# A change to a kernel

A Trainium2 kernel in raw Bass for eight cores. Each change is traced through the code before it is run; then its result is given, and at the end why.

## The inputs

From the reference program:

~~~python
kernel_name = 'mk_prb_d1_jaxref_2048_d1a537'
def setup_inputs(seed: int = 0):
    np.random.seed(seed)
    _w = jnp.asarray
    def _L0_attn_setup():
        import jax, jax.numpy as jnp
        import numpy as np
        HEADS = 16
        DIM_HEAD = 128
        key = jax.random.key(seed)
        k1, k2, k3 = jax.random.split(key, 3)
        B, N, D = (2, 2048, 2048)
        dim_inner = HEADS * DIM_HEAD
        x = jax.random.normal(k1, (B, N, D), dtype=jnp.float32)
        w_qkv = jax.random.normal(k2, (D, 3 * dim_inner), dtype=jnp.float32) * D ** (-0.5)
        w_out = jax.random.normal(k3, (dim_inner, D), dtype=jnp.float32) * dim_inner ** (-0.5)
        return {'x': x, 'w_qkv': w_qkv, 'w_out': w_out}
    _L0_attn_in = _L0_attn_setup()
    def _L0_ffn_setup():
        import jax, jax.numpy as jnp
        import numpy as np
        B, S, D, H = (4, 2048, 2048, 8192)
        def fwht(x):
            orig_shape = x.shape
            n = orig_shape[-1]
            x = x.reshape(-1, n)
            h = 1
            while h < n:
                xb = x.reshape(-1, n // (2 * h), 2, h)
                a = xb[:, :, 0, :]
                b = xb[:, :, 1, :]
                x = jnp.stack([a + b, a - b], axis=2).reshape(-1, n)
                h *= 2
            scale = jnp.asarray(1.0 / np.sqrt(n), dtype=x.dtype)
            return (x * scale).reshape(orig_shape)
        key = jax.random.key(seed)
        kx, k1, k2, k3 = jax.random.split(key, 4)
        x = jax.random.normal(kx, (B, S, D), dtype=jnp.float32)
        W1 = jax.random.normal(k1, (H, D), dtype=jnp.float32) * (1.0 / np.sqrt(D))
        W2 = jax.random.normal(k2, (D, H), dtype=jnp.float32) * (1.0 / np.sqrt(H))
        W3 = jax.random.normal(k3, (H, D), dtype=jnp.float32) * (1.0 / np.sqrt(D))
        return {'x': x, 'W1': W1, 'W2': W2, 'W3': W3}
    _L0_ffn_in = _L0_ffn_setup()
    _d = {
        "L0_attn_x": _L0_attn_in["x"],
        "L0_attn_w_qkv": _L0_attn_in["w_qkv"],
        "L0_attn_w_out": _L0_attn_in["w_out"],
        "L0_ffn_W1": _L0_ffn_in["W1"],
        "L0_ffn_W2": _L0_ffn_in["W2"],
        "L0_ffn_W3": _L0_ffn_in["W3"],
    }
    _x0 = _d["L0_attn_x"]
    _d["L0_attn_x"] = jax.random.normal(jax.random.fold_in(jax.random.key(seed), 1), (4, 4096, 2048), dtype=_x0.dtype)
    del _x0
    return _d
~~~

## The kernel

This version passes the check below. Parts that the changes do not touch are left out, as marked.

~~~python
import numpy as np
import ml_dtypes
import concourse.bass as bass
import concourse.mybir as mybir
from concourse.bass_utils import run_bass_kernel_spmd
from contextlib import ExitStack
F32 = mybir.dt.float32
BF16 = mybir.dt.bfloat16
AF = mybir.ActivationFunctionType
ALU = mybir.AluOpType
AX = mybir.AxisListType
D = 2048
SEQ = 4096
OWN = 2048
NH = 16
DH = 128
FH = 8192
NDC = 16
NU = 64
SCALE_Q = 1.0 / float(np.sqrt(128.0))
NEG = -1.0e30
def _popcount_and(n):
    i = np.arange(n)
    pc = np.zeros((n, n), dtype=np.int64)
    a = i[:, None] & i[None, :]
    while np.any(a):
        pc += a & 1
        a >>= 1
    return pc
def _hadamard(n):
    return np.where(_popcount_and(n) % 2 == 0, 1.0, -1.0).astype(np.float32)
def _h64_i2():
    h64 = _hadamard(64)
    m = np.zeros((128, 128), dtype=np.float32)
    for r2 in range(2):
        m[r2::2, r2::2] = h64
    return m
def _own(j, p):
    return 2 * p + j
def _order(j):
    out = []
    for g in range(8):
        a, b = 2 * g, 2 * g + 1
        out += [_own(1 - j, a), _own(j, a), _own(j, b), _own(1 - j, b)]
    return out
def _own_at(p):
    return 4 * (p // 2) + 1 + p % 2
def _amask(j):
    order = _order(j)
    m = np.zeros((128, 2, 256), dtype=np.float32)
    for i in range(2):
        qpos = 128 * _own(j, i) + np.arange(128)[:, None]
        kpos = np.concatenate([128 * t + np.arange(128) for t in order[2 * i:2 * i + 2]])
        m[:, i, :] = np.where(kpos[None, :] <= qpos, 0.0, NEG)
    return m.astype(ml_dtypes.bfloat16)
class Names:
    pass
def build_program():
    nc = bass.Bass("TRN2", target_bir_lowering=False)
    d = Names()
    def ext(name, shape, dt=F32, kind="ExternalInput"):
        return nc.dram_tensor(name, shape, dt, kind=kind).ap()
    d.xf = ext("xf", [SEQ, D])
    d.wq = ext("wq", [4, 128, NDC, 512])
    d.wk = ext("wk", [4, 128, NDC, 512])
    d.wv = ext("wv", [4, 128, NDC, 512])
    d.wout = ext("wout", [D, D])
    d.w13 = ext("w13", [NU, 128, 2 * D])
    d.w2 = ext("w2", [NU, 128, 4, 512])
    d.amask = ext("amask", [128, 2, 256], BF16)
    d.h128 = ext("h128", [128, 128])
    d.h64 = ext("h64", [128, 128])
    d.identf = ext("identf", [128, 128])
    d.out = ext("out", [OWN, D], F32, "ExternalOutput")
    d.WOB = ext("WOB", [D, D], BF16, "Internal")
    d.KS = ext("KS", [D, SEQ], BF16, "Internal")
    d.VS = ext("VS", [NH, 128, 32, DH], BF16, "Internal")
    d.QS = ext("QS", [4, 128, NH, 512], BF16, "Internal")
    d.XNT = ext("XNT", [4, 128, NDC, 512], BF16, "Internal")
    d.AS = ext("AS", [NH, 128, OWN], BF16, "Internal")
    d.W13S = ext("W13S", [NU, 128, 2 * D], BF16, "Internal")
    d.W2S = ext("W2S", [NU, 128, D], BF16, "Internal")
    with ExitStack() as es:
        d.cIdB = es.enter_context(nc.sbuf_tensor("cIdB", [128, 128], BF16)).ap()
        d.cIdF = es.enter_context(nc.sbuf_tensor("cIdF", [128, 128], F32)).ap()
        d.cH128 = es.enter_context(nc.sbuf_tensor("cH128", [128, 128], BF16)).ap()
        d.cH64 = es.enter_context(nc.sbuf_tensor("cH64", [128, 128], BF16)).ap()
        d.cEps = es.enter_context(nc.sbuf_tensor("cEps", [128, 1], F32)).ap()
        d.cst = nc.alloc_semaphore("cst")
        d.cstf = nc.alloc_semaphore("cstf")
        d.ceps = nc.alloc_semaphore("ceps")
        d.cwo = nc.alloc_semaphore("cwo")
        d.cw13 = nc.alloc_semaphore("cw13")
        d.unit = nc.alloc_semaphore("unit")
        blk = es.enter_context(nc.Block())
        _setup(nc, blk, d)
        p1_end = _projections(nc, blk, d)
        p3_end = _attention(nc, blk, d, p1_end)
        _ffn(nc, blk, d, p3_end)
    return nc
def _setup(nc, blk, d):
    def gpsimd(g):
        g.dma_start(out=d.cIdB[:], in_=d.identf[:]).then_inc(d.cst, 16)
        g.dma_start(out=d.cH128[:], in_=d.h128[:]).then_inc(d.cst, 16)
        g.dma_start(out=d.cH64[:], in_=d.h64[:]).then_inc(d.cst, 16)
    def sync(s):
        s.dma_start(out=d.cIdF[:], in_=d.identf[:]).then_inc(d.cstf, 16)
    def vector(v):
        v.memset(d.cEps[:], 1.0e-5).then_inc(d.ceps, 1)
    blk.gpsimd(gpsimd)
    blk.sync(sync)
    blk.vector(vector)
def _projections(nc, blk, d):
    with ExitStack() as es:
        def sb(name, shape, dt):
            return es.enter_context(nc.sbuf_tensor(name, shape, dt)).ap()
        sWk = sb("sWk", [128, 4, NDC, 512], BF16)
        sWv = sb("sWv", [128, 4, NDC, 512], BF16)
        sXT = sb("sXT", [128, 2, NDC, 512], BF16)
        sX = sb("sX", [128, 2, D], F32)
        sXn = sb("sXn", [128, 2, D], BF16)
        sStat = sb("sStat", [128, 2, 8], F32)
        sKev = sb("sKev", [128, 4, 512], BF16)
        sVst = sb("sVst", [128, 2, 4, 4, DH], BF16)
        sW2ld = sb("sW2ld", [128, 4, 512], BF16)
        sW2ev = sb("sW2ev", [128, 4, 512], BF16)
        pT = [es.enter_context(nc.psum_tensor(f"pT{i}", [128, 1024], BF16)).ap() for i in range(2)]
        pMM = [es.enter_context(nc.psum_tensor(f"pMM{i}", [128, 512], F32)).ap() for i in range(4)]
        pSA = [es.enter_context(nc.psum_tensor(f"pSA{i}", [128, 512], F32)).ap() for i in range(2)]
        S = nc.alloc_semaphore
        wvl = [S(f"p1_wvl{i}") for i in range(4)]
        wkl = [S(f"p1_wkl{i}") for i in range(4)]
        wql = [S(f"p1_wql{i}") for i in range(4)]
        xld = [S("p1_xld0"), S("p1_xld1")]
        xql = [S("p1_xql0"), S("p1_xql1")]
        xnst = S("p1_xnst")
        w2l = S("p1_w2l")
        w2st = S("p1_w2st")
        kst = [S(f"p1_kst{i}") for i in range(4)]
        vst = [S(f"p1_vst{i}") for i in range(2)]
        vLn = S("p1_vLn")
        vXt = S("p1_vXt")
        vV = S("p1_vV")
        aSq = S("p1_aSq")
        aSd = S("p1_aSd")
        aK = S("p1_aK")
        aA2 = S("p1_aA2")
        tT = S("p1_tT")
        tV = S("p1_tV")
        tK = S("p1_tK")
        tA = S("p1_tA")
        LN = 6
        groups = []
        for g in range(8):
            if g < 7:
                for b in range(4):
                    groups += [("v", g, b, i) for i in range(4)]
                    groups += [("k", g, b, i) for i in range(4)]
            else:
                groups += [("k", g, b, i) for b in range(4) for i in range(4)]
                groups += [("v", g, b, i) for b in range(4) for i in range(4)]
        NKV = len(groups)
        groups += [("q", l, b, i) for l in range(4) for b in range(4) for i in range(4)]
        NG = len(groups)
        v_before = [sum(x[0] == "v" for x in groups[:n]) for n in range(NG + 1)]
        k_before = [n - v_before[n] for n in range(NG + 1)]
        def bank_free(e, n):
            if n >= 4:
                if groups[n - 4][0] == "v":
                    e.wait_ge(vV, v_before[n - 4] + 1)
                else:
                    e.wait_ge(aK, k_before[n - 4] + 1)
        tile_after = {32 * g + 8 * b + 7: 4 * (g + 1) + b for g in range(7) for b in range(4)}
        w2_after = {32 + 3 * a: a for a in range(NU)}
        def tensor(e):
            e.wait_ge(d.cst, 48)
            def ln_tile(t):
                b = t % 2
                e.wait_ge(vLn, LN * (t + 1))
                for k in range(2):
                    n = 2 * t + k
                    if n >= 2:
                        e.wait_ge(vXt, n - 1)
                    for q in range(8):
                        dc = 8 * k + q
                        ins = e.transpose(pT[n % 2][:, 128 * q:128 * (q + 1)],
                                          sXn[:, b, 128 * dc:128 * (dc + 1)], d.cIdB[:])
                    ins.then_inc(tT, 1)
            def w2_unit(a):
                e.wait_ge(w2l, 16 * (a + 1))
                for k in range(4):
                    n = 4 * a + k
                    if n >= 2:
                        e.wait_ge(aA2, n - 1)
                    e.matmul(pSA[n % 2][:], d.cH128[:], sW2ld[:, k, :], start=True,
                             stop=True).then_inc(tA, 1)
            for t in range(4):
                ln_tile(t)
            for n, (kind, g, b, i) in enumerate(groups):
                p = pMM[n % 4]
                bank_free(e, n)
                if kind == "v":
                    if g == 0 and i == 0:
                        e.wait_ge(wvl[b], 16)
                    e.wait_ge(vXt, 2 * (4 * g + i + 1))
                    for dc in range(NDC):
                        ins = e.matmul(p[:], sXT[:, g % 2, dc, 128 * i:128 * (i + 1)],
                                       sWv[:, b, dc, :], start=(dc == 0), stop=(dc == NDC - 1))
                    ins.then_inc(tV, 1)
                elif kind == "k":
                    if g == 0 and i == 0:
                        e.wait_ge(wkl[b], 16)
                    e.wait_ge(vXt, 2 * (4 * g + 4))
                    for dc in range(NDC):
                        ins = e.matmul(p[:], sWk[:, b, dc, 128 * i:128 * (i + 1)],
                                       sXT[:, g % 2, dc, :], start=(dc == 0), stop=(dc == NDC - 1))
                    ins.then_inc(tK, 1)
                else:
                    if g == 0 and i == 0:
                        e.wait_ge(wql[b], 16)
                    if b == 0 and i == 0:
                        e.wait_ge(xql[g % 2], 16 * (g // 2 + 1))
                    for dc in range(NDC):
                        ins = e.matmul(p[:], sWk[:, b, dc, 128 * i:128 * (i + 1)],
                                       sXT[:, g % 2, dc, :], start=(dc == 0), stop=(dc == NDC - 1))
                    ins.then_inc(tK, 1)
                if n in tile_after:
                    ln_tile(tile_after[n])
                if n in w2_after:
                    w2_unit(w2_after[n])
        def vector(e):
            e.wait_ge(d.ceps, 1)
            def ln_tile(t):
                b = t % 2
                st = sStat[:, b, :]
                e.wait_ge(xld[b], 16 * (t // 2 + 1))
                if t >= 2:
                    e.wait_ge(aSd, t - 1)
                e.reduce_sum(st[:, 0:1], sX[:, b, :], axis=AX.X).then_inc(vLn, 1)
                e.wait_ge(vLn, LN * t + 1)
                e.tensor_scalar_mul(st[:, 1:2], st[:, 0:1], 1.0 / D).then_inc(vLn, 1)
                e.wait_ge(vLn, LN * t + 2)
                e.tensor_mul(st[:, 4:5], st[:, 1:2], st[:, 1:2]).then_inc(vLn, 1)
                e.wait_ge(aSq, t + 1)
                e.wait_ge(vLn, LN * t + 3)
                e.scalar_tensor_tensor(out=st[:, 3:4], in0=st[:, 2:3], scalar=1.0 / D,
                                       in1=st[:, 4:5], op0=ALU.mult,
                                       op1=ALU.subtract).then_inc(vLn, 1)
                e.wait_ge(aSd, t + 1)
                e.reciprocal(st[:, 6:7], st[:, 5:6]).then_inc(vLn, 1)
                e.wait_ge(vLn, LN * t + 5)
                e.tensor_scalar(out=sXn[:, b, :], in0=sX[:, b, :], scalar1=st[:, 1:2],
                                scalar2=st[:, 6:7], op0=ALU.subtract,
                                op1=ALU.mult).then_inc(vLn, 1)
                g, i = t // 4, t % 4
                if g >= 2 and i == 0:
                    e.wait_ge(tK, 16 * (g - 1))
                    e.wait_ge(tV, 16 * (g - 1))
                    e.wait_ge(xnst, 16 * (g - 1))
                for k in range(2):
                    n = 2 * t + k
                    e.wait_ge(tT, n + 1)
                    e.tensor_copy(out=sXT[:, g % 2, 8 * k:8 * (k + 1), 128 * i:128 * (i + 1)],
                                  in_=pT[n % 2][:].rearrange("p (a b) -> p a b", a=8)
                                  ).then_inc(vXt, 1)
            for t in range(4):
                ln_tile(t)
            for n, (kind, g, b, i) in enumerate(groups[:NKV]):
                if kind == "v":
                    m = v_before[n]
                    slot = (m // 4) % 2
                    e.wait_ge(tV, m + 1)
                    if i == 0 and m >= 8:
                        e.wait_ge(vst[slot], 64 * (m // 8))
                    e.tensor_copy(out=sVst[:, slot, :, i, :],
                                  in_=pMM[n % 4][:].rearrange("p (h r) -> p h r", h=4)
                                  ).then_inc(vV, 1)
                if n in tile_after:
                    ln_tile(tile_after[n])
        def scalar(e):
            e.wait_ge(d.ceps, 1)
            def ln_tile(t):
                b = t % 2
                st = sStat[:, b, :]
                e.wait_ge(xld[b], 16 * (t // 2 + 1))
                if t >= 2:
                    e.wait_ge(tT, 2 * (t - 1))
                    e.wait_ge(vLn, LN * (t - 1))
                e.activation(out=sXn[:, b, :], in_=sX[:, b, :], func=AF.Square,
                             accum_out=st[:, 2:3]).then_inc(aSq, 1)
                e.wait_ge(vLn, LN * t + 4)
                e.activation(out=st[:, 5:6], in_=st[:, 3:4], func=AF.Sqrt,
                             bias=d.cEps[:, 0:1]).then_inc(aSd, 1)
            def w2_unit(a):
                if a > 0:
                    e.wait_ge(w2st, 16 * a)
                for k in range(4):
                    n = 4 * a + k
                    e.wait_ge(tA, n + 1)
                    e.activation(out=sW2ev[:, k, :], in_=pSA[n % 2][:], func=AF.Identity,
                                 scale=SCALE_Q).then_inc(aA2, 1)
            for t in range(4):
                ln_tile(t)
            for n, (kind, g, b, i) in enumerate(groups):
                if kind != "v":
                    m = k_before[n]
                    e.wait_ge(tK, m + 1)
                    if m >= 4:
                        e.wait_ge(kst[m % 4], 16 * (m // 4))
                    e.activation(out=sKev[:, m % 4, :], in_=pMM[n % 4][:], func=AF.Identity,
                                 scale=SCALE_Q if kind == "q" else 1.0).then_inc(aK, 1)
                if n in tile_after:
                    ln_tile(tile_after[n])
                if n in w2_after:
                    w2_unit(w2_after[n])
        def sync(e):
            def x_load(t):
                if t >= 2:
                    e.wait_ge(vLn, LN * (t - 1))
                e.dma_start(out=sX[:, t % 2, :],
                            in_=d.xf[128 * t:128 * (t + 1), :]).then_inc(xld[t % 2], 16)
            def xn_store(g):
                e.wait_ge(vXt, 8 * (g + 1))
                e.dma_start(out=d.XNT[g // 2, :, :, 256 * (g % 2):256 * (g % 2 + 1)],
                            in_=sXT[:, g % 2, :, 128:384]).then_inc(xnst, 16)
            def w2_store(a):
                e.wait_ge(aA2, 4 * (a + 1))
                e.dma_start(out=d.W2S[:, 2 * a:2 * a + 2, :], in_=sW2ev[:]).then_inc(w2st, 16)
            def q_load(l):
                if l == 0:
                    e.wait_ge(xnst, 128)
                    e.wait_ge(tV, 112)
                    e.wait_ge(tK, 112)
                elif l == 1:
                    e.wait_ge(tV, 128)
                    e.wait_ge(tK, 128)
                else:
                    e.wait_ge(tK, 128 + 16 * (l - 1))
                e.dma_start(out=sXT[:, l % 2, :, :],
                            in_=d.XNT[l, :, :, :]).then_inc(xql[l % 2], 16)
            for t in range(4):
                x_load(t)
            for n, (kind, g, b, i) in enumerate(groups):
                if n < NKV and n % 32 == 0:
                    xn_store(g)
                if n < NKV and n % 8 == 0 and g < 7:
                    x_load(4 * (g + 1) + n % 32 // 8)
                if n == NKV - 16:
                    q_load(0)
                if n >= NKV and (n - NKV) % 16 == 0 and g < 3:
                    q_load(g + 1)
                if kind == "v":
                    m = v_before[n]
                    if i == 3:
                        e.wait_ge(vV, m + 1)
                        for hq in range(4):
                            e.dma_start(out=d.VS[4 * b + hq, :, 4 * g:4 * (g + 1), :],
                                        in_=sVst[:, (m // 4) % 2, hq, :, :]
                                        ).then_inc(vst[(m // 4) % 2], 16)
                else:
                    m = k_before[n]
                    c = 4 * b + i
                    e.wait_ge(aK, m + 1)
                    if kind == "k":
                        e.dma_start(out=d.KS[128 * c:128 * (c + 1), 512 * g:512 * (g + 1)],
                                    in_=sKev[:, m % 4, :]).then_inc(kst[m % 4], 16)
                    else:
                        e.dma_start(out=d.QS[g, :, c, :],
                                    in_=sKev[:, m % 4, :]).then_inc(kst[m % 4], 16)
                if n in w2_after:
                    w2_store(w2_after[n])
        def gpsimd(e):
            for b in range(4):
                e.dma_start(out=sWv[:, b, :, :], in_=d.wv[b, :, :, :]).then_inc(wvl[b], 16)
                e.dma_start(out=sWk[:, b, :, :], in_=d.wk[b, :, :, :]).then_inc(wkl[b], 16)
            for a in range(NU):
                if a > 0:
                    e.wait_ge(tA, 4 * a)
                else:
                    e.wait_ge(wkl[3], 16)
                e.dma_start(out=sW2ld[:], in_=d.w2[a, :, :]).then_inc(w2l, 16)
            for b in range(4):
                e.wait_ge(tK, 112 + 4 * (b + 1))
                e.dma_start(out=sWk[:, b, :, :], in_=d.wq[b, :, :, :]).then_inc(wql[b], 16)
            e.wait_ge(wql[3], 16)
            e.dma_start(out=d.WOB[:, :], in_=d.wout[:, :]).then_inc(d.cwo, 16)
            for u in range(16):
                e.wait_ge(tK, 128 + 4 * u)
                e.dma_start(out=d.W13S[u, :, :], in_=d.w13[u, :, :]).then_inc(d.cw13, 16)
        blk.tensor(tensor)
        blk.vector(vector)
        blk.scalar(scalar)
        blk.sync(sync)
        blk.gpsimd(gpsimd)
        def end(e):
            e.wait_ge(tK, 192)
            e.wait_ge(tV, 128)
            e.wait_ge(tA, 256)
            e.wait_ge(vXt, 64)
            e.wait_ge(vV, 128)
            e.wait_ge(aK, 192)
            e.wait_ge(aA2, 256)
            e.wait_ge(xnst, 128)
            e.wait_ge(w2st, 64 * 16)
            for i in range(4):
                e.wait_ge(kst[i], 48 * 16)
            for i in range(2):
                e.wait_ge(vst[i], 16 * 64)
        return end
def _attention(nc, blk, d, p1_end):
    with ExitStack() as es:
        def sb(name, shape, dt):
            return es.enter_context(nc.sbuf_tensor(name, shape, dt)).ap()
        cM = sb("cM", [128, 2, 256], BF16)
        sK = sb("sK", [128, 2, SEQ], BF16)
        sV = sb("sV", [128, 2, 32, DH], BF16)
        sQ = sb("sQ", [128, 2, 4, 512], BF16)
        sP = [sb(f"sP{l}", [128, 4, 1024 * (l + 1)], BF16) for l in range(4)]
        sPT = sb("sPT", [128, 4, 2, 512], BF16)
        sNM = sb("sNM", [128, 4, 4, 4], F32)
        sMn = sb("sMn", [128, 4, 4], F32)
        sDl = sb("sDl", [128, 4, 4, 4], F32)
        sL = sb("sL", [128, 4, 4, 4], F32)
        sF = sb("sF", [128, 4, 4, 4], F32)
        sFL = sb("sFL", [128, 4, 4, 4], F32)
        sLt = sb("sLt", [128, 4, 4], F32)
        sRi = sb("sRi", [128, 4, 4], F32)
        sSc = sb("sSc", [128, 4, 4, 4], F32)
        sA = sb("sA", [128, 2, 512], BF16)
        pS = [es.enter_context(nc.psum_tensor(f"p3pS{i}", [128, 1024], F32)).ap()
              for i in range(2)]
        pTT = [es.enter_context(nc.psum_tensor(f"p3pTT{i}", [128, 2, 512], BF16)).ap()
               for i in range(2)]
        pO = [es.enter_context(nc.psum_tensor(f"p3pO{i}", [128, 512], F32)).ap()
              for i in range(2)]
        S = nc.alloc_semaphore
        mld = S("p3_mld")
        ld = [S("p3_ld0"), S("p3_ld1")]
        ast = [S("p3_ast0"), S("p3_ast1")]
        tQK = S("p3_tQK")
        tTP = S("p3_tTP")
        tPV = S("p3_tPV")
        aE = S("p3_aE")
        aF = S("p3_aF")
        aPT = S("p3_aPT")
        aA = d.unit
        vNM = S("p3_vNM")
        vDl = S("p3_vDl")
        vSt = S("p3_vSt")
        vSc = S("p3_vSc")
        vPT = S("p3_vPT")
        vP = S("p3_vP")
        units = [(h, l) for h in range(NH) for l in range(4)]
        NUN = len(units)
        rows_segs = [[(i, s) for i in range(4) for s in range(l + 1)] for l in range(4)]
        base = [sum(4 * (l + 1) for _, l in units[:u]) for u in range(NUN + 1)]
        NB = base[NUN]
        LAG = 7
        def width(l, i, s):
            return 1024 if s < l else 256 * (i + 1)
        steps = []
        scaling = []
        ready, done = 0, 0
        for u in range(NUN):
            for k in range(4 * (units[u][1] + 1)):
                B = base[u] + k
                steps.append(("b", u, k))
                if k == 0 and u > 0:
                    steps.append(("c", u - 1, 0))
                    scaling += [("x", u - 1, x) for x in range(4 * (units[u - 1][1] + 1))]
                steps += scaling[:2]
                del scaling[:2]
                while ready < NUN and base[ready + 1] + LAG <= B + 1:
                    ready += 1
                if done < base[ready]:
                    v = max(x for x in range(NUN) if base[x] <= done)
                    steps.append(("p", v, done - base[v]))
                    done += 1
# ... lines 479 to 481 left out
        for J in range(done, NB):
            v = max(x for x in range(NUN) if base[x] <= J)
            steps.append(("p", v, J - base[v]))
        def on_a(J):
            return J % 5 in (0, 2, 4)
        to_a = [sum(on_a(x) for x in range(J)) for J in range(NB + 1)]
        def pair_out(e, J):
            if on_a(J):
                e.wait_ge(aPT, to_a[J] + 1)
            else:
                e.wait_ge(vPT, J - to_a[J] + 1)
        def first_row(l, jp):
            return max(0, jp - 4 * l)
        def tensor(e):
            p1_end(e)
            e.wait_ge(mld, 16)
            def batch(u, k):
                h, l = units[u]
                i, s = rows_segs[l][k]
                B = base[u] + k
                p = pS[B % 2]
                w = width(l, i, s)
                if l == 0 and k == 0:
                    e.wait_ge(ld[h % 2], 48 * (h // 2 + 1))
                if B >= 2:
                    e.wait_ge(aE, B - 1)
                for c0 in range(0, w, 512):
                    c1 = min(w, c0 + 512)
                    diag = s == l and c1 == w
                    ins = e.matmul(p[:, c0:c1], sQ[:, h % 2, l, 128 * i:128 * (i + 1)],
                                   sK[:, h % 2, 1024 * s + c0:1024 * s + c1],
                                   start=True, stop=not diag)
                    if diag:
                        ins = e.matmul(p[:, w - 256:w], d.cIdB[:], cM[:, i % 2, :],
                                       start=False, stop=True)
                ins.then_inc(tQK, 1)
            def transposes(u, jp):
                h, l = units[u]
                J = base[u] + jp
                i0 = first_row(l, jp)
                if jp % 4 == 0:
                    e.wait_ge(vP, base[u] + 4 * (jp // 4 + 1))
                if J >= 2:
                    pair_out(e, J - 2)
                for sub in range(2):
                    for i in range(i0, 4):
                        jb = 2 * jp + sub
                        ins = e.transpose(pTT[J % 2][:, sub, 128 * i:128 * (i + 1)],
                                          sP[l][:, i, 128 * jb:128 * (jb + 1)], d.cIdB[:])
                ins.then_inc(tTP, 1)
            def values(u, jp):
                h, l = units[u]
                J = base[u] + jp
                q0 = 128 * first_row(l, jp)
                pair_out(e, J)
                if jp == 0 and u >= 2:
                    e.wait_ge(aA, u - 1)
                for sub in range(2):
                    ins = e.matmul(pO[u % 2][:, q0:512], sV[:, h % 2, 2 * jp + sub, :],
                                   sPT[:, J % 4, sub, q0:512], start=(jp == 0 and sub == 0),
                                   stop=(jp == 4 * l + 3 and sub == 1))
                ins.then_inc(tPV, 1)
            before = None
            for kind, u, k in steps:
                if kind == "b":
                    batch(u, k)
                elif kind == "p":
                    transposes(u, k)
                    if before is not None:
                        values(*before)
                    before = (u, k)
            values(*before)
        def vector(e):
            p1_end(e)
            def batch(u, k):
                h, l = units[u]
                i, s = rows_segs[l][k]
                B = base[u] + k
                e.wait_ge(tQK, B + 1)
                if k == 0 and h > 0:
                    e.wait_ge(aE, base[u - 4 + 1])
                e.reduce_max(sNM[:, l, i, s:s + 1], pS[B % 2][:, 0:width(l, i, s)], axis=AX.X,
                             negate=True).then_inc(vNM, 1)
# ... lines 565 to 598 left out
            def scaled(u, x):
                h, l = units[u]
                s, i = x // 4, x % 4
                cols = slice(1024 * s, 1024 * s + width(l, i, s))
                e.wait_ge(vSc, u + 1)
                e.tensor_scalar_mul(sP[l][:, i, cols], sP[l][:, i, cols],
                                    sSc[:, l, i, s:s + 1]).then_inc(vP, 1)
            def pair(u, jp):
                h, l = units[u]
                J = base[u] + jp
# ... lines 609 to 627 left out
        def scalar(e):
            p1_end(e)
            def batch(u, k):
                h, l = units[u]
                i, s = rows_segs[l][k]
                B = base[u] + k
                w = width(l, i, s)
                e.wait_ge(vNM, B + 1)
                if k == 0 and h > 0:
                    e.wait_ge(tTP, base[u - 3])
                    e.wait_ge(vSc, u - 3)
                e.activation(out=sP[l][:, i, 1024 * s:1024 * s + w], in_=pS[B % 2][:, 0:w],
                             func=AF.Exp, bias=sNM[:, l, i, s:s + 1],
                             accum_out=sL[:, l, i, s:s + 1]).then_inc(aE, 1)
            def join(u):
                h, l = units[u]
                if l == 0:
                    return
                n = u - u // 4 - 1
                e.wait_ge(vDl, 2 * n + 2)
                e.activation(out=sF[:, l, :, 0:l + 1], in_=sDl[:, l, :, 0:l + 1],
                             func=AF.Exp).then_inc(aF, 1)
            def pair(u, jp):
                h, l = units[u]
                J = base[u] + jp
                q0 = 128 * first_row(l, jp)
                if on_a(J):
                    e.wait_ge(tTP, J + 1)
                    if J >= 4:
                        e.wait_ge(tPV, J - 3)
                    e.activation(out=sPT[:, J % 4, :, q0:512], in_=pTT[J % 2][:, :, q0:512],
                                 func=AF.Identity).then_inc(aPT, 1)
            def result(u):
                e.wait_ge(tPV, base[u + 1])
                if u >= 2:
                    e.wait_ge(ast[u % 2], 16 * (u // 2))
                e.activation(out=sA[:, u % 2, :], in_=pO[u % 2][:],
                             func=AF.Identity).then_inc(aA, 1)
            for kind, u, k in steps:
                if kind == "b":
                    batch(u, k)
                elif kind == "m":
                    join(u)
                elif kind == "p":
                    pair(u, k)
                    if u > 0 and k == 1:
                        result(u - 1)
            result(NUN - 1)
        def gpsimd(e):
            for u in range(NUN - 16):
                e.wait_ge(aA, u + 1)
                e.dma_start(out=d.W13S[16 + u, :, :],
                            in_=d.w13[16 + u, :, :]).then_inc(d.cw13, 16)
        def sync(e):
            p1_end(e)
            e.dma_start(out=cM[:], in_=d.amask[:, :, :]).then_inc(mld, 16)
            def loads(h):
                if h >= 2:
                    e.wait_ge(tQK, 40 * (h - 1))
                    e.wait_ge(tPV, 40 * (h - 1))
                e.dma_start(out=sK[:, h % 2, :],
                            in_=d.KS[128 * h:128 * (h + 1), :]).then_inc(ld[h % 2], 16)
                e.dma_start(out=sV[:, h % 2, :, :], in_=d.VS[h, :, :, :]).then_inc(ld[h % 2], 16)
                e.dma_start(out=sQ[:, h % 2, :, :],
                            in_=d.QS.rearrange("l p h q -> h p l q")[h, :, :, :]
                            ).then_inc(ld[h % 2], 16)
            loads(0)
            loads(1)
            for u, (h, l) in enumerate(units):
                e.wait_ge(aA, u + 1)
                e.dma_start(out=d.AS[h, :, 512 * l:512 * (l + 1)],
                            in_=sA[:, u % 2, :]).then_inc(ast[u % 2], 16)
                if l == 3 and h + 2 < NH:
                    loads(h + 2)
        blk.tensor(tensor)
# ... lines 703 to 706 left out
        def end(e):
            e.wait_ge(tQK, NB)
            e.wait_ge(tPV, NB)
            e.wait_ge(vP, NB)
            e.wait_ge(aA, NUN)
            e.wait_ge(ast[0], 16 * NUN // 2)
            e.wait_ge(ast[1], 16 * NUN // 2)
        return end
def _ffn(nc, blk, d, p3_end):
    with ExitStack() as es:
        def sb(name, shape, dt):
            return es.enter_context(nc.sbuf_tensor(name, shape, dt)).ap()
        NW2 = 6
        NXO = 4
# ... lines 721 to 730 left out
        pF = es.enter_context(nc.psum_tensor("p4pF", [128, 8, 512], F32)).ap()
        S = nc.alloc_semaphore
# ... lines 733 to 748 left out
        LEAD = 4
        def tensor(e):
            p3_end(e)
            def stage_b(n):
                b = n % 2
                e.wait_ge(vMu, n + 1)
                if n >= 2:
                    e.wait_ge(aH2, n - 1)
                e.matmul(pF[:, 4 + b, :], d.cH64[:], sHb[:, b, :], start=True,
                         stop=True).then_inc(tB, 1)
            for c in range(4):
                e.wait_ge(xnl, 16 * (c + 1))
                for u in range(NU):
# ... lines 762 to 764 left out
                    if n >= 2:
                        e.wait_ge(aSi, n - 1)
                    if c > 0 and u == 0:
                        e.wait_ge(vO, 8 * c - 3)
                    for dc in range(NDC):
# ... lines 770 to 772 left out
                    if n >= 2:
                        e.wait_ge(vMu, n - 1)
                    if c > 0 and u == 0:
                        e.wait_ge(vO, 8 * c - 1)
                    for dc in range(NDC):
# ... lines 778 to 781 left out
                    if u > 0:
                        stage_b(n - 1)
                def w2_tiles(half, u, tiles):
                    m = (2 * c + half) * NU + u
                    e.wait_ge(w2l[m % NW2], 16 * (m // NW2 + 1))
                    for ts in tiles:
                        for db in range(2):
                            ins = e.matmul(pF[:, 2 * ts + db, :],
                                           sH2[:, u, 128 * ts:128 * (ts + 1)],
                                           sW2t[:, m % NW2, 512 * db:512 * (db + 1)],
                                           start=(u == 0), stop=False)
                    return ins
                for half in range(2):
                    if half == 0:
                        e.wait_ge(aH2, NU * c + NU - 1)
                        if c > 0:
                            e.wait_ge(vO, 8 * c)
                        for u in range(LEAD):
                            w2_tiles(half, u, (3,))
                        stage_b(NU * c + NU - 1)
                        e.wait_ge(aSi, NU * (c + 1))
                        e.wait_ge(vMu, NU * (c + 1))
                        for u in range(LEAD):
                            w2_tiles(half, u, (0, 1))
                        e.wait_ge(aH2, NU * (c + 1))
                        for u in range(LEAD):
                            w2_tiles(half, u, (2,)).then_inc(tG, 1)
                    else:
                        e.wait_ge(vO, 8 * c + 3)
                        for u in range(LEAD):
                            w2_tiles(half, u, (0, 1, 2))
                        e.wait_ge(vO, 8 * c + 4)
                        for u in range(LEAD):
                            w2_tiles(half, u, (3,)).then_inc(tG, 1)
                    for u in range(LEAD, NU):
                        w2_tiles(half, u, range(4)).then_inc(tG, 1)
                    e.wait_ge(atl, 16 * (c + 1))
                    e.wait_ge(wol, 16 * (2 * c + half + 1))
                    for ts in range(4):
                        for cc in range(NH):
# ... lines 822 to 827 left out
        def scalar(e):
            p3_end(e)
            def stage_b(n):
                e.wait_ge(tB, n + 1)
                if n % NU == 0 and n > 0:
                    e.wait_ge(tG, 2 * n)
                e.activation(out=sH2[:, n % NU, :], in_=pF[:, 4 + n % 2, :], func=AF.Copy,
                             scale=0.125).then_inc(aH2, 1)
            for c in range(4):
                for u in range(NU):
                    n = NU * c + u
                    b = u % 2
                    if u > 0:
                        stage_b(n - 1)
                    e.wait_ge(tU, n + 1)
                    if n >= 2:
                        e.wait_ge(vMu, n - 1)
                    e.activation(out=sSil[:, b, :], in_=pF[:, b, :],
                                 func=AF.Silu).then_inc(aSi, 1)
                stage_b(NU * c + NU - 1)
        def vector(e):
            p3_end(e)
            for c in range(4):
                for u in range(NU):
                    n = NU * c + u
                    b = u % 2
                    e.wait_ge(tL, n + 1)
                    e.wait_ge(aSi, n + 1)
                    if n >= 2:
                        e.wait_ge(tB, n - 1)
                    e.tensor_tensor(out=sHb[:, b, :], in0=pF[:, 2 + b, :], in1=sSil[:, b, :],
                                    op=ALU.mult).then_inc(vMu, 1)
                for k in range(8 * c, 8 * c + 8):
                    ts = k % 4
                    e.wait_ge(xol[k % NXO], 16 * (k // NXO + 1))
                    if k >= 2:
                        e.wait_ge(ost[k % 2], 16 * (k // 2))
                    e.wait_ge(tO, k + 1)
                    e.tensor_tensor(out=sOut[:, k % 2, :],
                                    in0=pF[:, 2 * ts:2 * ts + 2, :].rearrange("p a b -> p (a b)"),
                                    in1=sXo[:, k % NXO, :], op=ALU.add).then_inc(vO, 1)
        def sync(e):
# ... lines 870 to 872 left out
            def xn_load(c):
                if c > 0:
                    e.wait_ge(tL, NU * c)
                e.dma_start(out=sXnTc[:, :, :], in_=d.XNT[c, :, :, :]).then_inc(xnl, 16)
            def w13_load(n):
                if n >= 3:
                    e.wait_ge(tL, n - 2)
                e.dma_start(out=sW13t[:, n % 3, :],
                            in_=d.W13S[n % NU, :, :]).then_inc(w13l[n % 3], 16)
            def w2_load(m):
                half, u = m // NU % 2, m % NU
                if m >= NW2:
                    e.wait_ge(tG, m - NW2 + 1)
                e.dma_start(out=sW2t[:, m % NW2, :],
                            in_=d.W2S[u, :, 1024 * half:1024 * (half + 1)]
                            ).then_inc(w2l[m % NW2], 16)
            def at_load(c):
                if c > 0:
                    e.wait_ge(tO, 8 * c)
                e.dma_start(out=sAt[:, :, :],
                            in_=d.AS.rearrange("h p q -> p h q")[:, :, 512 * c:512 * (c + 1)]
                            ).then_inc(atl, 16)
            def wo_load(i):
                if i > 0:
                    e.wait_ge(tO, 4 * i)
                e.dma_start(out=sWo[:, :, :],
                            in_=d.WOB.rearrange("(h p) n -> p h n", p=128)
                            [:, :, 1024 * (i % 2):1024 * (i % 2 + 1)]).then_inc(wol, 16)
            def x_load(k):
                t, half = 4 * (k // 8) + k % 4, k // 4 % 2
                if k >= NXO:
                    e.wait_ge(vO, k - NXO + 1)
                e.dma_start(out=sXo[:, k % NXO, :],
                            in_=d.xf[128 * _own_at(t):128 * (_own_at(t) + 1), 1024 * half:1024 * (half + 1)]
                            ).then_inc(xol[k % NXO], 16)
            def store(k):
                t, half = 4 * (k // 8) + k % 4, k // 4 % 2
                e.wait_ge(vO, k + 1)
                e.dma_start(out=d.out[128 * t:128 * (t + 1), 1024 * half:1024 * (half + 1)],
                            in_=sOut[:, k % 2, :]).then_inc(ost[k % 2], 16)
            xn_load(0)
            for n in range(3):
                w13_load(n)
            for c in range(4):
# ... lines 917 to 924 left out
                for u in range(NU):
                    w2_load(2 * NU * c + u)
                    if u == 8 and c < 3:
                        xn_load(c + 1)
                    if u in (40, 44, 48, 52):
                        x_load(8 * c + (u - 40) // 4)
                for u in range(NW2):
                    w2_load(2 * NU * c + NU + u)
# ... lines 933 to 935 left out
                for u in range(NW2, NU):
                    w2_load(2 * NU * c + NU + u)
                    if u in (40, 44, 48, 52):
                        x_load(8 * c + 4 + (u - 40) // 4)
                    if c < 3 and u >= NU - 3:
                        w13_load(NU * (c + 1) + u - (NU - 3))
            for k in range(28, 32):
# ... lines 943 to 949 left out
def kernel(L0_attn_x, L0_attn_w_qkv, L0_attn_w_out, L0_ffn_W1, L0_ffn_W2,
           L0_ffn_W3):
    x = np.asarray(L0_attn_x, dtype=np.float32)
    wqkv = np.asarray(L0_attn_w_qkv, dtype=np.float32)
    wq, wk, wv = (np.ascontiguousarray(
        wqkv[:, i * D:(i + 1) * D].reshape(NDC, 128, 4, 512).transpose(2, 1, 0, 3))
        for i in range(3))
# ... lines 957 to 969 left out
    for c in range(8):
        b, j = c // 2, c % 2
        xb = np.ascontiguousarray(x[b].reshape(32, 128, D)[_order(j)].reshape(SEQ, D))
        in_maps.append(dict(xf=xb, wq=wq, wk=wk, wv=wv, wout=wout, w13=w13, w2=w2,
                            amask=masks[j], h128=h128c, h64=h64c, identf=identf))
    res = run_bass_kernel_spmd(nc, in_maps, core_ids=list(range(8)))
# ... lines 976 to 983 left out
~~~

## The check

Each version is built for the chip and then run in the instruction-level simulator with its race detector on. The run must end, and the outputs must be finite and agree with the reference within bounds. A version can fail by a data race, a semaphore race, a deadlock, NaN or inf, wrong values, a read of memory that it has not written, or a refusal by the build. The simulator fills memory that was never written with NaN and refuses most reads of bytes that still belong to an earlier tile. The race detector takes semaphore waits and drains, with what follows from them, as order. Queue order serves between TensorE's matmuls and transposes, except in the row-tile case below; on another engine it does not order a compute instruction's write after an earlier compute instruction's read, whatever the distance. It also counts as data races, when nothing orders them, two engines on one PSUM bank and 32-partition quadrant, reads included; two matmuls from different row tiles of one tiling mode into one bank and quadrant; and two Pool instructions in which different Q7 cores both read or both write the same 16 partitions, the cores being counted from each operand's start partition. A wait on an engine's compute instruction covers its earlier compute instructions. Most reads of SBUF or PSUM bytes last written under another tensor's name are refused, padding included.

## Change 1, to the kernel above

~~~diff
--- before.py
+++ after.py
@@ -151,7 +151,11 @@
         tA = S("p1_tA")
         LN = 6
         groups = []
-        for g in range(8):
+        for b in range(4):
+            for g in range(2):
+                groups += [("v", g, b, i) for i in range(4)]
+                groups += [("k", g, b, i) for i in range(4)]
+        for g in range(2, 8):
             if g < 7:
                 for b in range(4):
                     groups += [("v", g, b, i) for i in range(4)]
@@ -170,11 +174,17 @@
                     e.wait_ge(vV, v_before[n - 4] + 1)
                 else:
                     e.wait_ge(aK, k_before[n - 4] + 1)
-        tile_after = {32 * g + 8 * b + 7: 4 * (g + 1) + b for g in range(7) for b in range(4)}
-        w2_after = {32 + 3 * a: a for a in range(NU)}
+        last = {g: max(n for n in range(NKV) if groups[n][1] == g) for g in range(8)}
+        ln_after = {0: 5, 2: 6, 4: 7, 40: 8, 48: 9, 56: 10, 58: 11}
+        tr_after = {1: 4, 3: 5, 5: 6, 7: 7, 55: 8, 57: 9, 59: 10, 61: 11}
+        for g in range(3, 8):
+            for b in range(4):
+                ln_after[32 * (g - 1) + 8 * b] = 4 * g + b
+                tr_after[32 * (g - 1) + 8 * b + 5] = 4 * g + b
+        w2_after = {64 + 5 * hu // 4: hu for hu in range(2 * NU)}
         def tensor(e):
             e.wait_ge(d.cst, 48)
-            def ln_tile(t):
+            def transposes(t):
                 b = t % 2
                 e.wait_ge(vLn, LN * (t + 1))
                 for k in range(2):
@@ -186,22 +196,23 @@
                         ins = e.transpose(pT[n % 2][:, 128 * q:128 * (q + 1)],
                                           sXn[:, b, 128 * dc:128 * (dc + 1)], d.cIdB[:])
                     ins.then_inc(tT, 1)
-            def w2_unit(a):
+            def w2_half(hu):
+                a = hu // 2
                 e.wait_ge(w2l, 16 * (a + 1))
-                for k in range(4):
+                for k in range(2 * (hu % 2), 2 * (hu % 2) + 2):
                     n = 4 * a + k
                     if n >= 2:
                         e.wait_ge(aA2, n - 1)
                     e.matmul(pSA[n % 2][:], d.cH128[:], sW2ld[:, k, :], start=True,
                              stop=True).then_inc(tA, 1)
             for t in range(4):
-                ln_tile(t)
+                transposes(t)
             for n, (kind, g, b, i) in enumerate(groups):
                 p = pMM[n % 4]
                 bank_free(e, n)
                 if kind == "v":
                     if g == 0 and i == 0:
-                        e.wait_ge(wvl[b], 16)
+                        e.wait_ge(wvl[b], 32)
                     e.wait_ge(vXt, 2 * (4 * g + i + 1))
                     for dc in range(NDC):
                         ins = e.matmul(p[:], sXT[:, g % 2, dc, 128 * i:128 * (i + 1)],
@@ -209,7 +220,7 @@
                     ins.then_inc(tV, 1)
                 elif kind == "k":
                     if g == 0 and i == 0:
-                        e.wait_ge(wkl[b], 16)
+                        e.wait_ge(wkl[b], 32)
                     e.wait_ge(vXt, 2 * (4 * g + 4))
                     for dc in range(NDC):
                         ins = e.matmul(p[:], sWk[:, b, dc, 128 * i:128 * (i + 1)],
@@ -217,17 +228,17 @@
                     ins.then_inc(tK, 1)
                 else:
                     if g == 0 and i == 0:
-                        e.wait_ge(wql[b], 16)
+                        e.wait_ge(wql[b], 32)
                     if b == 0 and i == 0:
                         e.wait_ge(xql[g % 2], 16 * (g // 2 + 1))
                     for dc in range(NDC):
                         ins = e.matmul(p[:], sWk[:, b, dc, 128 * i:128 * (i + 1)],
                                        sXT[:, g % 2, dc, :], start=(dc == 0), stop=(dc == NDC - 1))
                     ins.then_inc(tK, 1)
-                if n in tile_after:
-                    ln_tile(tile_after[n])
+                if n in tr_after:
+                    transposes(tr_after[n])
                 if n in w2_after:
-                    w2_unit(w2_after[n])
+                    w2_half(w2_after[n])
         def vector(e):
             e.wait_ge(d.ceps, 1)
             def ln_tile(t):
@@ -252,10 +263,11 @@
                 e.tensor_scalar(out=sXn[:, b, :], in0=sX[:, b, :], scalar1=st[:, 1:2],
                                 scalar2=st[:, 6:7], op0=ALU.subtract,
                                 op1=ALU.mult).then_inc(vLn, 1)
+            def copies(t):
                 g, i = t // 4, t % 4
                 if g >= 2 and i == 0:
-                    e.wait_ge(tK, 16 * (g - 1))
-                    e.wait_ge(tV, 16 * (g - 1))
+                    e.wait_ge(tK, k_before[last[g - 2] + 1])
+                    e.wait_ge(tV, v_before[last[g - 2] + 1])
                     e.wait_ge(xnst, 16 * (g - 1))
                 for k in range(2):
                     n = 2 * t + k
@@ -265,6 +277,8 @@
                                   ).then_inc(vXt, 1)
             for t in range(4):
                 ln_tile(t)
+                copies(t)
+            ln_tile(4)
             for n, (kind, g, b, i) in enumerate(groups[:NKV]):
                 if kind == "v":
                     m = v_before[n]
@@ -275,8 +289,10 @@
                     e.tensor_copy(out=sVst[:, slot, :, i, :],
                                   in_=pMM[n % 4][:].rearrange("p (h r) -> p h r", h=4)
                                   ).then_inc(vV, 1)
-                if n in tile_after:
-                    ln_tile(tile_after[n])
+                if n in ln_after:
+                    ln_tile(ln_after[n])
+                if n in tr_after:
+                    copies(tr_after[n])
         def scalar(e):
             e.wait_ge(d.ceps, 1)
             def ln_tile(t):
@@ -291,15 +307,16 @@
                 e.wait_ge(vLn, LN * t + 4)
                 e.activation(out=st[:, 5:6], in_=st[:, 3:4], func=AF.Sqrt,
                              bias=d.cEps[:, 0:1]).then_inc(aSd, 1)
-            def w2_unit(a):
-                if a > 0:
+            def w2_half(hu):
+                a = hu // 2
+                if a > 0 and hu % 2 == 0:
                     e.wait_ge(w2st, 16 * a)
-                for k in range(4):
+                for k in range(2 * (hu % 2), 2 * (hu % 2) + 2):
                     n = 4 * a + k
                     e.wait_ge(tA, n + 1)
                     e.activation(out=sW2ev[:, k, :], in_=pSA[n % 2][:], func=AF.Identity,
                                  scale=SCALE_Q).then_inc(aA2, 1)
-            for t in range(4):
+            for t in range(5):
                 ln_tile(t)
             for n, (kind, g, b, i) in enumerate(groups):
                 if kind != "v":
@@ -309,10 +326,10 @@
                         e.wait_ge(kst[m % 4], 16 * (m // 4))
                     e.activation(out=sKev[:, m % 4, :], in_=pMM[n % 4][:], func=AF.Identity,
                                  scale=SCALE_Q if kind == "q" else 1.0).then_inc(aK, 1)
-                if n in tile_after:
-                    ln_tile(tile_after[n])
+                if n in ln_after:
+                    ln_tile(ln_after[n])
                 if n in w2_after:
-                    w2_unit(w2_after[n])
+                    w2_half(w2_after[n])
         def sync(e):
             def x_load(t):
                 if t >= 2:
@@ -338,13 +355,13 @@
                     e.wait_ge(tK, 128 + 16 * (l - 1))
                 e.dma_start(out=sXT[:, l % 2, :, :],
                             in_=d.XNT[l, :, :, :]).then_inc(xql[l % 2], 16)
-            for t in range(4):
+            for t in range(7):
                 x_load(t)
             for n, (kind, g, b, i) in enumerate(groups):
-                if n < NKV and n % 32 == 0:
+                if n in (0, 8) or n in range(64, NKV, 32):
                     xn_store(g)
-                if n < NKV and n % 8 == 0 and g < 7:
-                    x_load(4 * (g + 1) + n % 32 // 8)
+                if n >= 2 and n - 2 in ln_after and ln_after[n - 2] + 2 < 32:
+                    x_load(ln_after[n - 2] + 2)
                 if n == NKV - 16:
                     q_load(0)
                 if n >= NKV and (n - NKV) % 16 == 0 and g < 3:
@@ -367,22 +384,33 @@
                     else:
                         e.dma_start(out=d.QS[g, :, c, :],
                                     in_=sKev[:, m % 4, :]).then_inc(kst[m % 4], 16)
-                if n in w2_after:
-                    w2_store(w2_after[n])
+                if n in w2_after and w2_after[n] % 2 == 1:
+                    w2_store(w2_after[n] // 2)
         def gpsimd(e):
             for b in range(4):
-                e.dma_start(out=sWv[:, b, :, :], in_=d.wv[b, :, :, :]).then_inc(wvl[b], 16)
-                e.dma_start(out=sWk[:, b, :, :], in_=d.wk[b, :, :, :]).then_inc(wkl[b], 16)
+                for half in range(2):
+                    if b > 0:
+                        e.wait_ge(wkl[b - 1], 16 * (half + 1))
+                    e.dma_start(out=sWv[:, b, 8 * half:8 * half + 8, :],
+                                in_=d.wv[b, :, 8 * half:8 * half + 8, :]).then_inc(wvl[b], 16)
+                for half in range(2):
+                    e.wait_ge(wvl[b], 16 * (half + 1))
+                    e.dma_start(out=sWk[:, b, 8 * half:8 * half + 8, :],
+                                in_=d.wk[b, :, 8 * half:8 * half + 8, :]).then_inc(wkl[b], 16)
             for a in range(NU):
                 if a > 0:
                     e.wait_ge(tA, 4 * a)
                 else:
-                    e.wait_ge(wkl[3], 16)
+                    e.wait_ge(wkl[3], 32)
                 e.dma_start(out=sW2ld[:], in_=d.w2[a, :, :]).then_inc(w2l, 16)
             for b in range(4):
                 e.wait_ge(tK, 112 + 4 * (b + 1))
-                e.dma_start(out=sWk[:, b, :, :], in_=d.wq[b, :, :, :]).then_inc(wql[b], 16)
-            e.wait_ge(wql[3], 16)
+                for half in range(2):
+                    if b > 0:
+                        e.wait_ge(wql[b - 1], 16 * (half + 1))
+                    e.dma_start(out=sWk[:, b, 8 * half:8 * half + 8, :],
+                                in_=d.wq[b, :, 8 * half:8 * half + 8, :]).then_inc(wql[b], 16)
+            e.wait_ge(wql[3], 32)
             e.dma_start(out=d.WOB[:, :], in_=d.wout[:, :]).then_inc(d.cwo, 16)
             for u in range(16):
                 e.wait_ge(tK, 128 + 4 * u)
~~~

### Trace

1. Hunks, in the diff's order.
   - `groups`: the first 64 entries become b-major over g = 0, 1; g = 2..7 keep their order.
   - New tables `last`, `ln_after`, `tr_after`, and `w2_after` in half units.
   - Tensor: `ln_tile` becomes `transposes` (pT, sXn, tT); `w2_unit` becomes `w2_half` (pSA, sW2ld, tA); the weight waits on wvl/wkl/wql become 32.
   - Vector: `ln_tile` is split from `copies` (sXT, vXt), with new counts on tK and tV; the prologue adds `ln_tile(4)`.
   - Scalar: five prologue tiles; `w2_half` (sW2ev, aA2, w2st).
   - Sync: seven prologue `x_load`s, new positions for `xn_store`, `x_load`, `w2_store`.
   - Pool: each weight block is loaded in two halves with throttle waits on wvl, wkl, wql.

2. Group indices. For the first 64, n = 16b + 8g + i for v and +4 for k. Group g = 2 then starts at 64, g = 3 at 96, g = 7 at 224 (k 224..239, v 240..255). NKV = 256 and NG = 320. `last` gives 55, 63, 95, 127, ..., 255. The v groups still come in runs of four, so `slot = (m // 4) % 2` and the sync store at i == 3 agree. Totals are 128 v and 192 k/q, which match the `end` waits (kst 48·16, vst 16·64).

3. Are the first tiles ready in time? Prologue tiles 0..3 are normalised, transposed and copied, then `ln_tile(4)`. Sync's `x_load(6)` waits vLn ≥ 30, which is tile 4 on Vector. That needs xld[0] ≥ 48 from `x_load(4)`, issued earlier, and Scalar's tile 4, which waits tT ≥ 6 (tile 2's transposes, also prologue). No cycle there.

4. Trips n = 0..8. At n = 0 Vector and Scalar run tile 5: Scalar waits tT ≥ 8, met by the prologue. Tensor transposes tile 4 after n = 1 (vLn ≥ 30). At n = 2 tile 6 waits tT ≥ 10, given after n = 1; sync's `x_load(7)` at n = 2 waits vLn ≥ 36, tile 5. At n = 4 tile 7 waits tT ≥ 12, given after n = 3, and xld[1] ≥ 64 from `x_load(7)`. Tile 6 transposes follow n = 5, tile 7 n = 7. Sync at n = 4 and 6 issues `x_load(8)` and `x_load(9)` behind vLn 42 and 48. At n = 8 `xn_store(1)` waits vXt ≥ 16, given by `copies(7)` at n = 7, which needs no later sync step. Tensor's group 8 waits vXt ≥ 10. Every wait points backwards.

5. Does tile 8 overwrite sXT slot 0 while b = 3, g = 0 still reads it? Those groups are 48..55. `copies(8)` sits after n = 55 and waits tK ≥ `k_before[56]` = 28 and tV ≥ 28, so all 56 groups are complete. The old constant 16 would not have covered this; the new count does. Tiles 9..11 follow on Vector after that wait. Slot 1: `copies(12)` at n = 69 waits tK and tV ≥ 32, covering group 63. `copies(16)` at 101 waits 48 and 48, covering group 95; `copies(28)` at 197 waits 96 and 96, covering group 191.

6. Middle tiles. Tile 8 is normalised at 40 (Scalar tT ≥ 14), tile 9 at 48 (tT ≥ 16), tile 10 at 56 (tT ≥ 18, given after 55), tile 11 at 58 (tT ≥ 20, after 57). Their transposes follow 55, 57, 59, 61; group 64 needs vXt ≥ 18, group 67 needs 24. `x_load(10)` at n = 42 waits vLn 54 (tile 8), `x_load(11)` at 50 waits 60, `x_load(12)` at 58 waits 66, `x_load(13)` at 60 waits 72. Each is issued after its trigger and before its use. From g = 3 on, tile 4g+b is normalised at 32(g−1)+8b and transposed five groups later. The last load, tile 31, comes at n = 202 and is used at 216, transposed after 221, before group 224. Tiles 7..31 each load exactly once, since `ln_after` holds 5..31 and the guard is `+ 2 < 32`.

7. Buffers sX, sXn, sStat after the split. Scalar's Square into sXn waits tT ≥ 2(t−1) and vLn ≥ 6(t−1), so readers and writer of tile t−2 are done. Vector's normalise waits on aSq. `x_load(t)` waits vLn ≥ 6(t−1), which covers Vector's own read and, through aSq, Scalar's. Stat columns are guarded by aSd ≥ t−1 and the vLn steps, both kept. pT reuse is guarded by vXt ≥ n−1. Nothing was lost with the split.

8. XNT stores: n = 0, 8, 64, 96, ..., 224 give g = 0..7, eight stores and xnst = 128. `copies` at g = 2 waits xnst ≥ 16 with store 1 possibly in flight. Could store 1 satisfy it? In the passing version, store 1 at n = 32 waits only vXt ≥ 16 and Vector's tile 8 waits xnst ≥ 16 after that, so store 1 was already unordered with that wait. This shape is therefore present in code the detector accepts, and here both stores stay on the same sync queue. The position changed, the ordering relation did not.

9. W2 halves. `64 + 5 * hu // 4` gives 64, 65, 66, 67, 69, ..., 222 at hu = 127: 128 distinct keys, so none is overwritten. Tensor waits w2l ≥ 16(a+1), and the pSA wait aA2 ≥ n−1 still runs over n = 4a+k. Pool reloads sW2ld only after tA ≥ 4a, all four matmuls. Scalar at an even half waits w2st ≥ 16a; the store of a−1 is issued by sync at the preceding odd half's n, behind aA2 ≥ 4a, which Scalar has given. Example: unit 0's halves are at 64 and 65, its store at sync n = 65, unit 1's first half at 66. Sync at 65 needs work from n ≤ 65 only. No loop forms. tA and aA2 end at 256.

10. Weight halves. Each half writes `8 * half : 8 * half + 8`, together all sixteen chunks, cast by Pool's queue, the issuer the Trainium skill's DMA page requires for casts. Tensor waits 32 on wvl, wkl, wql before the first use, always at g == 0, i == 0 (n = 16b, 16b+4, and the q groups). A full 32 covers both halves. The wq reload of sWk[b] waits tK ≥ 116 + 4b, after g = 7's k groups of block b, and k order still ends there.

11. Are the Pool waits at 16 a semaphore race? Both sWv halves for b = 0 are issued back to back, then `e.wait_ge(wvl[b], 16 * (half + 1))` with half = 0 waits 16; the Trainium skill's DMA page warns that two DMAs sharing a semaphore can fill such a count between them. The data does not rest on it: the next transfer writes a different buffer, so these are pacing waits only. As a race rule it remains the one doubtful point, being a partial count with two increments outstanding on one queue. The xnst wait of step 8 is the same relation on another queue, and there it passed. The doubt shrinks without vanishing.

12. Weighing: counts, buffer reuse and wait direction all close. The riskiest new data access is `copies(8)` into sXT slot 0, closed by `e.wait_ge(tK, k_before[last[g - 2] + 1])` and its tV partner. The only residual fault would be a semaphore race at Pool's partial waits. The expectation is a pass.

Verdict before the run: it passes the check (chance of passing: 83 in 100).

### Result

The version failed with a semaphore race.

~~~text
SemaphoreRace: Pool (I-9996) waits for semaphore $106 p1_wvl0 >= 16, which can be met by Pool (I-9994) (incremented it to 16) and also by Pool (I-9995) (incremented it to 32): on hardware the wait may pass after either.
~~~

## Trying a fix

Step 11 found this fault: p1_wvl0 is $106, its two half loads are I-9994 and I-9995, and I-9996 is the wait at 16. The partial waits on `wkl[b - 1]` and `wql[b - 1]` share it. All three need 32, the count of both halves.

~~~diff
--- before.py
+++ after.py
@@ -391,9 +391,9 @@
                 for half in range(2):
                     if b > 0:
-                        e.wait_ge(wkl[b - 1], 16 * (half + 1))
+                        e.wait_ge(wkl[b - 1], 32)
                     e.dma_start(out=sWv[:, b, 8 * half:8 * half + 8, :],
                                 in_=d.wv[b, :, 8 * half:8 * half + 8, :]).then_inc(wvl[b], 16)
                 for half in range(2):
-                    e.wait_ge(wvl[b], 16 * (half + 1))
+                    e.wait_ge(wvl[b], 32)
                     e.dma_start(out=sWk[:, b, 8 * half:8 * half + 8, :],
                                 in_=d.wk[b, :, 8 * half:8 * half + 8, :]).then_inc(wkl[b], 16)
@@ -408,5 +408,5 @@
                 for half in range(2):
                     if b > 0:
-                        e.wait_ge(wql[b - 1], 16 * (half + 1))
+                        e.wait_ge(wql[b - 1], 32)
                     e.dma_start(out=sWk[:, b, 8 * half:8 * half + 8, :],
                                 in_=d.wq[b, :, 8 * half:8 * half + 8, :]).then_inc(wql[b], 16)
~~~

Each semaphore gains exactly 32 from its two halves, so no increment is left uncounted. Pool waits only on loads it has already issued, so no cycle arises, and at most two half blocks are in flight. The halves and the pacing stay. The main risk is a fault the early stop hid, above all the XNT store of g = 1 beside `xnst` at 16; the loads of tiles 4 to 7 separate the stores as before. Chance of passing: 87 in 100.

The patched version passed the check.

The run confirms that with 32 at the three pacing waits the check ends clean; the version was not run on a chip, and no hunk was tested alone. It cures the race but adds more order than needed: the first half of `sWk` no longer overlaps the second half of `sWv`. "All three need 32" is too strong; a semaphore per half would do. "Pool waits only on loads it has already issued" omits `tA` and `tK`. Of "the loads of tiles 4 to 7", only `x_load(7)` follows store 0.

## Why change 1 failed

The deciding rule is the message's: a wait that different increments can meet. Between DMA increments of one size, as here, an uncounted one is safe only when it is ordered after the wait or after the increments counted. With two DMAs in flight on one semaphore, an intermediate count does not say which has landed.

Before the change each block was one DMA with one increment, so a wait for 16 was a wait for all of it.

By the code a chip would lose only pacing. The ambiguous waits guard no bytes: Tensor reads weights after the full 32, and the `wq` reload of `sWk` is held by `e.wait_ge(tK, 112 + 4 * (b + 1))`. Not run on a chip.

The trace in hindsight. Step 11 named the line and the pair, then discounted them: "these are pacing waits only" and "there it passed". The check fails an ambiguous wait whatever it protects, and step 11's own words, "a partial count with two increments outstanding on one queue", fitted the printed `b = 0` trip. That was enough to forecast a semaphore race.

Step 11 also took false comfort from step 8: it called the `xnst` wait "the same relation on another queue" and carried its acceptance over to the Pool DMAs. `xnst` is indeed accepted in the original and in the patched version; no message says why. The relation is not the same. Store 1 is issued only after `vXt >= 16`, which needs tile 7 and so the full count of `x_load(7)`, and sync issues that load after store 0. Both transfers span 128 partitions and so use all 16 engines, and by the Trainium skill's DMA page an engine's increment lands only after that engine's earlier writes, so store 0 has landed before store 1 is issued. Step 8 missed this link, and the two Pool halves have none like it.

The index counts in steps 2 to 7, 9 and 10 hold on recount.

To carry over. When one DMA is split into halves that share a semaphore, check each wait for the partial count: if both halves can be outstanding, this check reports it even where the wait only paces. Acceptance of a similar wait on another queue does not clear it.
